# A change to a kernel

A Trainium2 kernel in raw Bass. Each change is traced through the code before it is run; then its result is given, and at the end why.

## The inputs

From the reference program:

~~~python
kernel_name = 'mk_macaron_d1_jaxref_r8_d34b66'
~~~

The reference program's inputs, by name, type and shape:

~~~text
L0_attn_hidden_states: float32 [1, 2048, 512]
L0_attn_Wq: float32 [4096, 512]
L0_attn_Wk: float32 [1024, 512]
L0_attn_Wv: float32 [1024, 512]
L0_attn_Wo: float32 [512, 4096]
L0_attn_Wg: float32 [4096, 512]
L0_attn_Win: float32 [32, 512]
L0_attn_dt_bias: float32 [32]
L0_attn_A_log_bias: float32 [32]
L0_attn_gnorm_w: float32 [128]
L0_ffn_router_weight: float32 [64, 512]
L0_ffn_router_bias: float32 [64]
L0_ffn_expert_bias: float32 [64, 512]
~~~

## The kernel

This version passes the check below. Parts that the changes do not touch are left out, as marked.

~~~python
from contextlib import ExitStack
import numpy as np
import concourse.bass as bass
from concourse import mybir
F32 = mybir.dt.float32
BF16 = mybir.dt.bfloat16
ALU = mybir.AluOpType
ACT = mybir.ActivationFunctionType
AX = mybir.AxisListType
P = 128
HID = 512
KT = HID // P
H, KVH = 32, 8
G = H // KVH
L = 2048
NCH = L // P
BLK = 4
TB = BLK * P
NB = L // TB
NE = 64
# ... lines 21 to 26 left out
NFILL = 2 + 2 * G
PEEL = 3
# ... lines 29 to 35 stand in the diff
LO_POOL = {n: HI[n][:1] for n in HI}
# ... lines 37 to 48 left out
def z_turn(n, last=False):
# ... lines 50 to 53 left out
    b, item = divmod(use, NFILL)
    return FILL_BANK[item] if b else (item + 2) % 3
def out_bank(n, last):
    return OUT_BANK_END[n] if last and n in OUT_BANK_END else OUT_BANK[(n + 2) % BLK]
# ... lines 58 to 61 left out
def build(nc, x, cos, sin, masks, wall, rwt, rb, eb2, wint, dtb, alog, gn, out):
    rows_dram = nc.dram_tensor("rows_dram", (NCH, KVH, GW), F32).ap()
    with ExitStack() as ctx:
        def sb(name, shape, dt=F32):
            return ctx.enter_context(nc.sbuf_tensor(name, shape, dt))
# ... lines 67 to 70 left out
            def at(self, g, idx):
                assert self.base + idx >= 0 or (isinstance(g, int) and g * self.per + self.base + idx >= 0), "waits are above zero"
                return g * self.per + (self.base + idx + 1)
        ACC = sb("ACC", [P, NCH, HID])
# ... lines 75 to 86 left out
        DT = sb("DT", [P, NCH * H])
        DCH = sb("DCH", [P, NCH * H])
        NG = sb("NG", [P, NCH * H])
        ROWS = sb("ROWS", [P, 2, GW])
        AFTER = sb("AFTER", [P, P])
        IDF = sb("IDF", [P, P])
        IDB = sb("IDB", [P, P], BF16)
        HALF = sb("HALF", [P, G])
        EPSC = sb("EPSC", [P, G])
        GNH = sb("GNH", [P, 1])
        RWT = sb("RWT", [P, KT, NE])
# ... lines 98 to 110 stand in the diff
            return BANK[1] if f < NB else BANK[3]
        def mix(f, i):
            return BANK[2 + i] if f < NB else BANK[(2, 6, 4, 5)[i]]
        def xn(f, i):
            return XN[:, f % 2, i, :] if f < NB else TXN[:, (f - NB) % 3, i, :]
        def xnt(f, i):
            return XNT[:, i, :] if f < NB else TXNT[:, i, :]
        def memory(stack, tensors):
            return [stack.enter_context(nc.sbuf_tensor(name, shape, dt)) for name, shape, dt in tensors]
# ... lines 120 to 126 stand in the diff
        WVF = sb("WVF", [P, G, P])
# ... lines 128 to 130 left out
        SS = sb("SS", [P, G])
# ... lines 132 to 165 left out
        out_free = Sem("out_free", NCH, free=1)
# ... lines 167 to 204 left out
        f_mv, f_ve, f_rstd, f_nmr = ([Sem(f"{n}{w}", 1) for w in range(2)] for n in ("f_mv", "f_ve", "f_rstd", "f_nmr"))
# ... lines 206 to 212 stand in the diff
        f_tp2, f_xth, f_xtl = (Sem(n, 4) for n in ("f_tp2", "f_xth", "f_xtl"))
        d_dot, d_x, d_abs, d_e, d_e2, d_g, d_cum, d_exp, d_wj, d_turned, d_rows = (Sem(n, 1) for n in (
            "d_dot", "d_x", "d_abs", "d_e", "d_e2", "d_g", "d_cum", "d_exp", "d_wj", "d_turned", "d_rows"))
        d_sent, after_ready = Sem("d_sent"), Sem("after_ready")
# ... lines 217 to 223 stand in the diff
        block = ctx.enter_context(nc.Block())
# ... lines 225 to 232 left out
        def tab(T, g, n):
            at = n % NCH * H + n // NCH * G
# ... lines 235 to 251 stand in the diff
                             else wall[bass.ds(g, 1), i].rearrange("a p n -> (a p) n")).then_inc(w_landed[i % 2].sem, 16)
            def load_rows(g, n):
                at = g + n // NCH
                if n >= 2:
                    sp.wait_ge(decay_ready.sem, decay_ready.at(g, n - 2))
# ... lines 257 to 270 left out
            def step(g, n, last):
                if not (last and n >= NCH - 3):
                    load_rows(g, n + 3)
                for i in weights_at(LOADS, n, last):
# ... lines 275 to 281 stand in the diff
                step(KVH - 1, n, True)
            for k in range(NB - 1):
                sp.wait_ge(f_acc.sem, f_acc.at(NB + k, 3))
                sp.dma_start(out[k], ACC[:, k * BLK:(k + 1) * BLK, :]).then_inc(out_sent.sem, 16)
            for i in range(BLK):
                if i < 2:
                    sp.wait_ge(f_acc.sem, f_acc.at(2 * NB - 1, i))
                else:
                    sp.wait_ge(f_end.sem, f_end.at(0, i - 2))
                sp.dma_start(out[NB - 1][:, i, :], ACC[:, (NB - 1) * BLK + i, :]).then_inc(out_sent.sem, 16)
            sp.wait_ge(out_sent.sem, 16 * (NB - 1 + BLK))
# ... lines 293 to 339 stand in the diff
                if 2 <= f < NB:
                    pe.wait_ge(f_xtl.sem, f_xtl.at(f - 2, i))
# ... lines 342 to 351 left out
        def act_turned(act, f, chunks=range(BLK)):
            for i in chunks:
                act.wait_ge(f_tp.sem, f_tp.at(f, i))
                if f > NB:
                    act.wait_ge(f_lg.sem, f_lg.at(f - 1, 0))
                nc.scalar.activation(xnt(f, i), (BANK[0] if f == NB else mix(f, i))[:, :], ACT.Copy).then_inc(f_xnt.sem, 1)
        def pe_logits(pe, f, chunks=range(BLK)):
# ... lines 359 to 367 left out
            if BLK - 1 in chunks:
# ... lines 369 to 374 stand in the diff
            for i in range(BLK):
                ins = nc.vector.max(MX[:, i, :], LG[:, i, :])
            ins.then_inc(f_mx.sem, 1)
            dve.wait_ge(f_mx.sem, f_mx.at(f, 0))
            nc.vector.tensor_scalar(NM[:, :], MX[:, :, 0], -1.0, None, ALU.mult).then_inc(f_nm.sem, 1)
            for i in range(BLK):
                ins = nc.vector.match_replace(MR[:, i, :], MX[:, i, :], LG[:, i, :], -3.0e38)
# ... lines 382 to 414 stand in the diff
            ins.then_inc(f_wt.sem, 1)
        def act_weights(act, f):
            act.wait_ge(f_wt.sem, f_wt.at(f, 0))
            nc.scalar.activation(WT[:, :, :], turned(f)[:, 0:256].bitcast(BF16).rearrange("p (b t) -> p b t", b=BLK),
                                 ACT.Copy).then_inc(f_wtc.sem, 1)
        def pe_mix(pe, f):
            pe.wait_ge(f_wtc.sem, f_wtc.at(f, 0))
# ... lines 422 to 445 stand in the diff
                                               ALU.mult, ALU.add).then_inc(f_ax.sem, 1)
        def pool_sum(pool, f, i):
            pool.wait_ge(f_ax.sem, f_ax.at(f, i))
            A = chunks_of(f)
            nc.gpsimd.tensor_tensor(A[:, i, :], A[:, i, :], xn(f, i), ALU.add).then_inc(f_acc.sem, 1)
        def dve_last(dve, f, chunks):
# ... lines 452 to 455 left out
            for i in chunks:
                dve.wait_ge(f_ax.sem, f_ax.at(f, i))
                dve.wait_ge(f_mix.sem, f_mix.at(f, i))
                nc.vector.tensor_tensor(A[:, i, :], A[:, i, :], mix(f, i)[:, :], ALU.add).then_inc(f_end.sem, 1)
        def pe_turn2(pe, f):
            for i in range(BLK):
# ... lines 462 to 468 stand in the diff
                pe.wait_ge(f_xtl.sem, f_xtl.at(f, i))
                tok = f * TB + i * P
                for k in range(KT):
                    ins = mm3(DOTS[:, (f * BLK + i) * H:(f * BLK + i + 1) * H],
                              XTH[:, k, tok:tok + P], XTL[:, k, tok:tok + P], WINH[:, k, :], WINL[:, k, :],
                              k == 0, k == KT - 1)
            ins.then_inc(d_dot.sem, 1)
        def act_turned2(act, f):
            for i in range(BLK):
                act.wait_ge(f_tp2.sem, f_tp2.at(f, i))
                nc.scalar.activation(XTH[:, :, f * TB + i * P:f * TB + (i + 1) * P],
                                     mix(f, i)[:, :].rearrange("p (k t) -> p k t", k=KT), ACT.Copy).then_inc(f_xth.sem, 1)
        def dve_turned2(dve, f):
            for i in range(BLK):
                dve.wait_ge(f_xth.sem, f_xth.at(f, i))
                tok = f * TB + i * P
# ... lines 485 to 529 stand in the diff
                ins = nc.tensor.matmul(B_T[:, j * BH:(j + 1) * BH], lhs, GF[:, f * BH:(f + 1) * BH], start=True, stop=True)
            ins.then_inc(d_cum.sem, 1)
        def act_sums(act, f):
            act.wait_ge(d_cum.sem, d_cum.at(f, 0))
            nc.scalar.activation(NG[:, f * BH:(f + 1) * BH], B_T[:, 0:BH], ACT.Copy, scale=-1.0)
            for j, dst in enumerate((EG, WJ, DCH)):
                ins = nc.scalar.activation(dst[:, f * BH:(f + 1) * BH], B_T[:, j * BH:(j + 1) * BH], ACT.Exp)
            ins.then_inc(d_exp.sem, 1)
        def pe_rows(pe, f):
            pe.wait_ge(d_exp.sem, d_exp.at(f, 0))
            if f:
                pe.wait_ge(d_rows.sem, d_rows.at(f - 1, 0))
            nc.tensor.transpose(B_T[:, 3 * BH:4 * BH], NG[:, f * BH:(f + 1) * BH], IDF[:, :]).then_inc(d_turned.sem, 1)
        def act_rows(act, f):
            act.wait_ge(d_turned.sem, d_turned.at(f, 0))
            nc.scalar.activation(NGT[:, f, :], B_T[:, 3 * BH:4 * BH], ACT.Copy).then_inc(d_rows.sem, 1)
        def pool_wj(pool, f):
            cols = slice(f * BH, (f + 1) * BH)
            pool.wait_ge(d_exp.sem, d_exp.at(f, 0))
            nc.gpsimd.tensor_tensor(WJ[:, cols], WJ[:, cols], DT[:, cols], ALU.mult).then_inc(d_wj.sem, 1)
        @block.tensor
# ... lines 551 to 573 stand in the diff
# ... lines 574 to 582 left out
            def fill(g, b, item, n, fresh, gw):
# ... lines 584 to 604 left out
                else:
                    t = t0 + (item - PG) * P
                    for k in range(KT):
# ... lines 608 to 610 left out
# ... lines 611 to 616 stand in the diff
# ... lines 617 to 669 left out
            def project_out(g, n, last=False):
# ... lines 671 to 681 left out
                for h in range(G):
# ... lines 683 to 686 left out
# ... lines 687 to 698 stand in the diff
            def step(g, n, last):
                b, s = divmod(n, BLK)
                def slot(x):
                    if x in filled(n, last):
                        fill(g, b + 1, filled(n, last)[x], n, b == NB - 1, g + 1)
                if not (last and n == NCH - 1):
# ... lines 705 to 710 stand in the diff
                    pe_turn(pe, NB, (n - NCH + 4,))
# ... lines 712 to 726 left out
                if last and n == NCH - 1:
# ... lines 728 to 734 stand in the diff
                step(KVH - 1, n, True)
# ... lines 736 to 751 left out
# ... lines 752 to 758 stand in the diff
            def split_hi(g, i):
                act.wait_ge(w_landed[i % 2].sem, g * (NPIECE // 2 * 16) + (i // 2 + 1) * 16)
                nc.scalar.activation(WH[:, i, :], STAGE[:, i % 2, :], ACT.Copy).then_inc(wh_ready.sem, 1)
# ... lines 762 to 792 left out
            def keys_hi(g, b):
                act.wait_ge(kt_full.sem, kt_full.at(g, b))
                act.wait_ge(cs_full.sem, cs_full.at(g, cs_event(4 * (b - 1) - 1)))
                nc.scalar.activation(KDH[:, b % 2, :], B_T[:, :], ACT.Copy).then_inc(kdh_ready.sem, 1)
# ... lines 797 to 808 left out
            def wv_hi(g, n):
                if n % NCH == NCH - 1:
                    return
                act.wait_ge(wvf_ready.sem, wvf_ready.at(g, cs_event(n)))
                act.wait_ge(cs_full.sem, cs_full.at(g, cs_event(n - 1)))
                nc.scalar.activation(WVH[:, :], WVF[:, :, :].rearrange("p h e -> p (h e)"), ACT.Copy).then_inc(wvh_ready.sem, 1)
# ... lines 815 to 820 left out
            def square(g, n):
# ... lines 822 to 826 left out
                for h in range(G):
                    ins = nc.scalar.activation(YF[:, h * P:(h + 1) * P], B_PV[:, h * P:(h + 1) * P], ACT.Square,
                                               scale=float(P) ** -0.5, accum_out=SS[:, h:h + 1])
                ins.then_inc(ss_ready.sem, 1)
            def zt_hi(g, n):
# ... lines 832 to 869 stand in the diff
# ... lines 870 to 875 left out
            def step(g, n, last):
# ... lines 877 to 908 left out
                if n:
# ... lines 910 to 916 stand in the diff
                if n % NCH == 2:
# ... lines 918 to 923 stand in the diff
                    slot("B")
# ... lines 925 to 930 stand in the diff
                    slot("C")
                if s == 1 and now:
                    slot("B")
# ... lines 934 to 946 stand in the diff
                step(KVH - 1, n, True)
# ... lines 948 to 956 stand in the diff
        @block.gpsimd
        def _(pool):
# ... lines 959 to 963 left out
            def split_lo(g, i):
                pool.wait_ge(wh_ready.sem, wh_ready.at(g, i))
                nc.gpsimd.tensor_tensor(WL[:, i, :], STAGE[:, i % 2, :], WH[:, i, :], ALU.subtract).then_inc(wl_of(i)[0].sem, 1)
# ... lines 967 to 1001 left out
            def inv_rms(g, n):
                pool.wait_ge(ss_ready.sem, ss_ready.at(g, n))
                nc.gpsimd.tensor_tensor(RM[:, :], SS[:, :], EPSC[:, :], ALU.add).then_inc(rm_ready.sem, 1)
                pool.wait_ge(rm_ready.sem, rm_ready.at(g, n))
                pool.wait_ge(z_ready.sem, z_ready.at(g, n - 1))
# ... lines 1007 to 1027 stand in the diff
            mask_rows(0, 0)
# ... lines 1029 to 1032 left out
            def step(g, n, last):
# ... lines 1034 to 1049 left out
                if s < 2 and now:
# ... lines 1051 to 1059 stand in the diff
                    wv_lo(g, n + 1)
# ... lines 1061 to 1068 left out
                if last and n == NCH - 2:
# ... lines 1070 to 1076 stand in the diff
                step(KVH - 1, n, True)
# ... lines 1078 to 1083 left out
        def _(dve):
# ... lines 1085 to 1113 stand in the diff
            def times_cos(g, b, j, use):
# ... lines 1115 to 1140 left out
            def keys_lo(g, b):
                dve.wait_ge(kdh_ready.sem, kdh_ready.at(g, b))
                dve.wait_ge(cs_full.sem, cs_full.at(g, cs_event(4 * (b - 1) - 1)))
                nc.vector.tensor_tensor(KDL[:, b % 2, :], B_T[:, :], KDH[:, b % 2, :], ALU.subtract).then_inc(turn_free.sem, 1)
# ... lines 1145 to 1204 left out
            def add_out(g, n, last=False):
                dve.wait_ge(out_full.sem, out_full.at(g, n))
                nc.vector.tensor_tensor(ACC[:, n % NCH, :], ACC[:, n % NCH, :], RING[out_bank(n, last)][:, :], ALU.add).then_inc(out_free.sem, 1)
            for item in range(NFILL):
                use = use_of(0, item)
                if item - 2 in (1, 2):
# ... lines 1211 to 1218 stand in the diff
                    silu2(0, 0, item - PG, use)
# ... lines 1220 to 1222 left out
            def step(g, n, last):
# ... lines 1224 to 1233 left out
                def next_lo():
                    for i in weights_at(LO_DVE, n, last):
# ... lines 1236 to 1241 stand in the diff
                    add(FILLS[0]["C"])
# ... lines 1243 to 1245 left out
                if s != 2 and n >= PEEL:
# ... lines 1247 to 1254 stand in the diff
                combine(g, n)
# ... lines 1256 to 1260 left out
                if s < 2 and now:
                    add(now["A"])
# ... lines 1263 to 1270 stand in the diff
                if s == 1 and n >= PEEL:
# ... lines 1272 to 1279 left out
                if n % NCH != 2:
# ... lines 1281 to 1287 stand in the diff
                step(KVH - 1, n, True)
# ... lines 1289 to 1310 left out
    masks = np.concatenate([(t[:, None] > t[None, :]), (t[:, None] <= t[None, :]), (t[:, None] == t[None, :])], 1).astype(f)
# ... lines 1312 to 1318 left out
    cos, sin, masks = constants()
# ... lines 1320 to 1332 left out
        "eb2": np.concatenate([a["expert_bias"]] * 2, 0), "wint": by_tile(a["Win"]), "dtb": rep(a["dt_bias"]),
# ... lines 1334 to 1342 left out
~~~

## The check

Each version is built for the chip and then run in the instruction-level simulator with its race detector on. The run must end, and the outputs must be finite and agree with the reference within bounds. A version can fail by a data race, a semaphore race, a deadlock, NaN or inf, wrong values, a read of memory that it has not written, or a refusal by the build. The simulator fills memory that was never written with NaN and refuses most reads of bytes that still belong to an earlier tile.

## Change 1, to the kernel above

~~~diff
--- before.py
+++ after.py
@@ -29,7 +29,7 @@
 FILLS = {0: {"A": 0, "B": 1, "C": 2}, 1: {"A": 3, "B": 4, "C": 5}, 2: {"A": 6, "B": 7}, 3: {"A": 8, "B": 9}}
 FILL_BANK = (0, 1, 2, 1, 0, 1, 2, 0, 2, 1)
 OUT_BANK = (0, 2, 1, 2)
-OUT_BANK_END = {10: 1, 11: 2, 12: 1, 13: 2, 14: 1, 15: 1}
+OUT_BANK_END = {10: 0, 11: 1, 12: 0, 13: 1, 14: 0, 15: 0}
 AFTER_FILL = {0: 3, 1: 2, 3: 2, 5: 2, 7: 3, 8: 2}
 AFTER_FILL_PEELED = {0: 3, 1: 3, 2: 3, 3: 2, 4: 4, 5: 2, 6: 4, 7: 3}
 HI = {9: (0, 1), 10: (2, 3), 11: (4, 5), 12: (6, 7), 13: (8, 9), 17: (10, 11), 18: (12, 13)}
@@ -98,13 +98,13 @@
         RB = sb("RB", [P, NE])
         EBH = sb("EBH", [P, HID], BF16)
         EBL = sb("EBL", [P, HID], BF16)
-        BS = sb("BS", [P, 2, BLK, 6])
-        MV = sb("MV", [P, 2, BLK, 2])
-        VE = sb("VE", [P, 2, BLK])
-        RSTD = sb("RSTD", [P, 2, BLK])
-        NMR = sb("NMR", [P, 2, BLK])
+        BS = sb("BS", [P, 2, 2, BLK, 6])
+        MV = sb("MV", [P, 2, 2, BLK, 2])
+        VE = sb("VE", [P, 2, 2, BLK])
+        RSTD = sb("RSTD", [P, 2, 2, BLK])
+        NMR = sb("NMR", [P, 2, 2, BLK])
         BANK = [ctx.enter_context(nc.psum_tensor(f"B{i}", [P, 512], F32)) for i in range(8)]
-        RING = (BANK[0], BANK[1], BANK[3])
+        RING = (BANK[1], BANK[3], BANK[0])
         B_S, B_PV, B_IN, B_CS, B_T = BANK[2], *BANK[4:8]
         LOGITS, DOTS = BANK[0], BANK[6]
         def turned(f):
@@ -120,7 +120,7 @@
         with ExitStack() as over:
             MASKS, ONES, DTB, ALOG, SPD, GF, NGT = memory(over, (
                 ("MASKS", [P, 3, P], F32), ("ONES", [P, P], F32), ("DTB", [P, H], F32), ("ALOG", [P, H], F32),
-                ("SPD", [P, 2, 7, BLK * H], F32), ("GF", [P, NCH * H], F32), ("NGT", [P, NB, P], F32)))
+                ("SPD", [P, 7, 2 * BLK * H], F32), ("GF", [P, NCH * H], F32), ("NGT", [P, NB, P], F32)))
         PF = sb("PF", [P, GW])
         PH = sb("PH", [P, 2, GW], BF16)
         PL = sb("PL", [P, 2, GW], BF16)
@@ -206,7 +206,7 @@
         f_bs, f_xn = ([Sem(f"{n}{w}", 4) for w in range(2)] for n in ("f_bs", "f_xn"))
         f_tp, f_xnt, f_lg, f_mx, f_mr, f_nm, f_ex = (Sem(n, k) for n, k in (
             ("f_tp", 4), ("f_xnt", 4), ("f_lg", 1), ("f_mx", 1), ("f_mr", 1), ("f_nm", 1), ("f_ex", 1)))
-        f_gate, f_l = Sem("f_gate", 9), Sem("f_l", 1)
+        f_gate, f_l, f_s8, f_ws = Sem("f_gate", 7), Sem("f_l", 1), Sem("f_s8", 1), Sem("f_ws", 1)
         f_wt, f_wtc, f_mix, f_ax, f_acc = (Sem(n, k) for n, k in (
             ("f_wt", 1), ("f_wtc", 1), ("f_mix", 4), ("f_ax", 4), ("f_acc", 4)))
         f_end = Sem("f_end", 4)
@@ -217,7 +217,8 @@
         d_series = Sem("d_series", 13)
         a_ready = Sem("a_ready")
         x_landed = [Sem(f"x_landed{i}") for i in range(NB)]
-        c_landed = Sem("c_landed")
+        x0_landed = [Sem(f"x0_landed{i}") for i in range(BLK)]
+        id_landed, router_landed, c_landed = Sem("id_landed"), Sem("router_landed"), Sem("c_landed")
         rope_landed = Sem("rope_landed")
         out_sent = Sem("out_sent")
         const_pool, const_dve, const_act = Sem("const_pool"), Sem("const_dve"), Sem("const_act")
@@ -235,17 +236,21 @@
             return T[:, at + g * G:at + (g + 1) * G] if isinstance(g, int) else T[:, bass.ds(g * G + at, G)]
         @block.sync
         def _(sp):
-            for k in range(NB):
+            for i in range(BLK):
+                sp.dma_start(ACC[:, i, :], x[0][:, i, :]).then_inc(x0_landed[i].sem, 16)
+            sp.dma_start(IDF[:, :], masks[:, 2 * P:3 * P]).then_inc(id_landed.sem, 16)
+            sp.dma_start(RWT[:, :, :], rwt).then_inc(router_landed.sem, 16)
+            sp.dma_start(RB[:, :], rb).then_inc(router_landed.sem, 16)
+            sp.dma_start(ACC[:, BLK:2 * BLK, :], x[1]).then_inc(x_landed[1].sem, 16)
+            for dst, src in ((MASKS[:, :, :], masks), (EBF[:, :], eb2), (WINF[:, :, :], wint), (DTB[:, :], dtb),
+                             (ALOG[:, :], alog), (GN[:, :], gn)):
+                sp.dma_start(dst, src).then_inc(c_landed.sem, 16)
+            for k in range(2, NB):
                 sp.dma_start(ACC[:, k * BLK:(k + 1) * BLK, :], x[k]).then_inc(x_landed[k].sem, 16)
-                if k == 0:
-                    for dst, src in ((MASKS[:, :, :], masks), (IDF[:, :], masks[:, 2 * P:3 * P]), (RWT[:, :, :], rwt),
-                                     (RB[:, :], rb), (EBF[:, :], eb2), (WINF[:, :, :], wint), (DTB[:, :], dtb),
-                                     (ALOG[:, :], alog), (GN[:, :], gn)):
-                        sp.dma_start(dst, src).then_inc(c_landed.sem, 16)
             sp.dma_start(COS[:, :], cos).then_inc(rope_landed.sem, 16)
             sp.dma_start(SIN[:, :], sin).then_inc(rope_landed.sem, 16)
             def load_piece(g, i, before):
-                if not (isinstance(g, int) and i < 2):
+                if g or i >= 2:
                     signal, k = wl_of((i - 2) % NPIECE)
                     sp.wait_ge(signal.sem, signal.at(before if i < 2 else g, k))
                 sp.dma_start(STAGE[:, i % 2, :], wall[g, i] if isinstance(g, int)
@@ -275,7 +280,7 @@
                     load_piece(g + 1 if n >= PEEL else g, i, g)
             for n in range(PEEL):
                 step(0, n, False)
-            with sp.Fori(0, KVH - 1) as g:
+            for g in range(KVH - 1):
                 for n in steps(False):
                     step(g, n, False)
             for n in steps(True):
@@ -293,47 +298,52 @@
         def chunks_of(f):
             return ACC[:, f % NB * BLK:(f % NB + 1) * BLK, :]
         def dve_stats(dve, w, f, chunks=range(BLK)):
-            if w == 0 and f < NB:
+            if w == 0 and 0 < f < NB:
                 dve.wait_ge(x_landed[f].sem, 16)
-            if w == 1:
-                dve.wait_ge(f_acc.sem, f_acc.at(f, 3))
-            if f:
-                dve.wait_ge(f_nmr[w].sem, f_nmr[w].at(f - 1, 0))
+            if f >= 2:
+                dve.wait_ge(f_nmr[w].sem, f_nmr[w].at(f - 2, 0))
             A = chunks_of(f)
             for i in chunks:
+                if w == 0 and f == 0:
+                    dve.wait_ge(x0_landed[i].sem, 16)
+                if w == 1:
+                    dve.wait_ge(f_acc.sem, f_acc.at(f, i))
                 if f >= NB:
                     dve.wait_ge(out_free.sem, out_free.at(KVH - 1, (f - NB) * BLK + i))
-                nc.vector.bn_stats(BS[:, w, i, :], A[:, i, :]).then_inc(f_bs[w].sem, 1)
+                nc.vector.bn_stats(BS[:, w, f % 2, i, :], A[:, i, :]).then_inc(f_bs[w].sem, 1)
             if BLK - 1 not in chunks:
                 return
             dve.wait_ge(f_bs[w].sem, f_bs[w].at(f, BLK - 1))
             for i in range(BLK):
-                ins = nc.vector.bn_aggr(MV[:, w, i, :], BS[:, w, i, :])
+                ins = nc.vector.bn_aggr(MV[:, w, f % 2, i, :], BS[:, w, f % 2, i, :])
             ins.then_inc(f_mv[w].sem, 1)
         def pool_rstd(pool, w, f):
             pool.wait_ge(f_mv[w].sem, f_mv[w].at(f, 0))
-            if f:
-                pool.wait_ge(f_xn[w].sem, f_xn[w].at(f - 1, 3))
-            nc.gpsimd.tensor_tensor(VE[:, w, :], MV[:, w, :, 1], EPSC[:, :], ALU.add)
-            nc.gpsimd.tensor_scalar(NMR[:, w, :], MV[:, w, :, 0], -1.0, None, ALU.mult).then_inc(f_ve[w].sem, 1)
+            if f >= 2:
+                pool.wait_ge(f_xn[w].sem, f_xn[w].at(f - 2, 3))
+            nc.gpsimd.tensor_tensor(VE[:, w, f % 2, :], MV[:, w, f % 2, :, 1], EPSC[:, :], ALU.add)
+            nc.gpsimd.tensor_scalar(NMR[:, w, f % 2, :], MV[:, w, f % 2, :, 0], -1.0, None, ALU.mult).then_inc(f_ve[w].sem, 1)
             pool.wait_ge(f_ve[w].sem, f_ve[w].at(f, 0))
-            nc.gpsimd.tensor_tensor(RSTD[:, w, :], VE[:, w, :], HALF[:, 0:BLK], ALU.pow).then_inc(f_rstd[w].sem, 1)
+            nc.gpsimd.tensor_tensor(RSTD[:, w, f % 2, :], VE[:, w, f % 2, :], HALF[:, 0:BLK], ALU.pow).then_inc(f_rstd[w].sem, 1)
             pool.wait_ge(f_rstd[w].sem, f_rstd[w].at(f, 0))
-            nc.gpsimd.tensor_tensor(NMR[:, w, :], NMR[:, w, :], RSTD[:, w, :], ALU.mult).then_inc(f_nmr[w].sem, 1)
+            nc.gpsimd.tensor_tensor(NMR[:, w, f % 2, :], NMR[:, w, f % 2, :], RSTD[:, w, f % 2, :], ALU.mult).then_inc(f_nmr[w].sem, 1)
         def act_normalise(act, w, f, chunks=range(BLK)):
             act.wait_ge(f_nmr[w].sem, f_nmr[w].at(f, 0))
             if w == 1:
-                act.wait_ge(f_ax.sem, f_ax.at(f, 3))
-            elif 2 <= f < NB:
-                act.wait_ge(f_tp2.sem, f_tp2.at(f - 2, 3))
+                act.wait_ge(f_lg.sem, f_lg.at(min(f + 1, NB - 1), 0))
+                if f:
+                    act.wait_ge(f_tp2.sem, f_tp2.at(f - 1, 3))
             elif f >= NB + 3:
                 act.wait_ge(f_acc.sem, f_acc.at(f - 3, 3))
             elif f >= NB:
                 act.wait_ge(ring_full.sem, ring_full.at(KVH - 1, use_of(NB - 1, NFILL - 1)))
+            elif f >= 2:
+                act.wait_ge(f_acc.sem, f_acc.at(f - 2, 3))
             A = chunks_of(f)
             for i in chunks:
-                nc.scalar.activation(xn(f, i), A[:, i, :], ACT.Identity, bias=NMR[:, w, i:i + 1],
-                                     scale=RSTD[:, w, i:i + 1]).then_inc(f_xn[w].sem, 1)
+                into = xnt(f, i) if w else xn(f, i)
+                nc.scalar.activation(into, A[:, i, :], ACT.Identity, bias=NMR[:, w, f % 2, i:i + 1],
+                                     scale=RSTD[:, w, f % 2, i:i + 1]).then_inc(f_xn[w].sem, 1)
         def pe_turn(pe, f, chunks=range(BLK)):
             for i in chunks:
                 pe.wait_ge(f_xn[0].sem, f_xn[0].at(f, i))
@@ -369,6 +379,8 @@
                 ins.then_inc(f_lg.sem, 1)
         def dve_gate(dve, f):
             dve.wait_ge(f_lg.sem, f_lg.at(f, 0))
+            if f == 0:
+                dve.wait_ge(router_landed.sem, 32)
             nc.vector.tensor_tensor(LG[:, :, :], LOGITS[:, 0:BLK * NE].rearrange("p (b e) -> p b e", b=BLK),
                                     RB[:, None, :].broadcast_to([P, BLK, NE]), ALU.add).then_inc(f_l.sem, 1)
             dve.wait_ge(f_l.sem, f_l.at(f, 0))
@@ -382,33 +394,31 @@
             ins.then_inc(f_mr.sem, 1)
             dve.wait_ge(f_mr.sem, f_mr.at(f, 0))
             nc.vector.tensor_tensor(MK[:, :, :], LG[:, :, :], MR[:, :, :], ALU.not_equal).then_inc(f_gate.sem, 1)
+            dve.wait_ge(f_ex.sem, f_ex.at(f, 0))
+            nc.vector.reciprocal(RC[:, :], SUM[:, :]).then_inc(f_gate.sem, 1)
             dve.wait_ge(f_gate.sem, f_gate.at(f, 0))
-            dve.wait_ge(f_ex.sem, f_ex.at(f, 0))
-            nc.vector.tensor_reduce(SUM[:, :], EX[:, :, :], AX.X, ALU.add).then_inc(f_gate.sem, 1)
             nc.vector.tensor_tensor(WU[:, :, :], MK[:, :, :], EX[:, :, :], ALU.mult).then_inc(f_gate.sem, 1)
             dve.wait_ge(f_gate.sem, f_gate.at(f, 1))
-            nc.vector.reciprocal(RC[:, :], SUM[:, :]).then_inc(f_gate.sem, 1)
-            dve.wait_ge(f_gate.sem, f_gate.at(f, 2))
-            nc.vector.tensor_reduce(S8[:, :], WU[:, :, :], AX.X, ALU.add).then_inc(f_gate.sem, 1)
+            nc.vector.tensor_scalar(HRC[:, :], RC[:, :], 0.5, None, ALU.mult).then_inc(f_gate.sem, 1)
             dve.wait_ge(f_gate.sem, f_gate.at(f, 3))
-            nc.vector.tensor_scalar(HRC[:, :], RC[:, :], 0.5, None, ALU.mult).then_inc(f_gate.sem, 1)
-            dve.wait_ge(f_gate.sem, f_gate.at(f, 5))
             nc.vector.tensor_tensor(WN[:, :, :], WU[:, :, :], HRC[:, :, None].broadcast_to([P, BLK, NE]), ALU.mult).then_inc(f_gate.sem, 1)
-            nc.vector.tensor_tensor(WS[:, f % 2, :], S8[:, :], HRC[:, :], ALU.mult)
-            dve.wait_ge(f_gate.sem, f_gate.at(f, 6))
+            dve.wait_ge(f_gate.sem, f_gate.at(f, 4))
             if f:
                 dve.wait_ge(f_wt.sem, f_wt.at(f - 1, 0))
             nc.vector.tensor_copy(WHL[:, :, 0:NE], WN[:, :, :]).then_inc(f_gate.sem, 1)
-            dve.wait_ge(f_gate.sem, f_gate.at(f, 7))
+            dve.wait_ge(f_gate.sem, f_gate.at(f, 5))
             nc.vector.tensor_tensor(WHL[:, :, NE:2 * NE], WN[:, :, :], WHL[:, :, 0:NE], ALU.subtract).then_inc(f_gate.sem, 1)
+            nc.vector.tensor_reduce(S8[:, :], WU[:, :, :], AX.X, ALU.add).then_inc(f_s8.sem, 1)
+            dve.wait_ge(f_s8.sem, f_s8.at(f, 0))
+            nc.vector.tensor_tensor(WS[:, f % 2, :], S8[:, :], HRC[:, :], ALU.mult).then_inc(f_ws.sem, 1)
         def act_exp(act, f):
             act.wait_ge(f_nm.sem, f_nm.at(f, 0))
             act.wait_ge(f_l.sem, f_l.at(f, 0))
             for i in range(BLK):
-                ins = nc.scalar.activation(EX[:, i, :], LG[:, i, :], ACT.Exp, bias=NM[:, i:i + 1])
+                ins = nc.scalar.activation(EX[:, i, :], LG[:, i, :], ACT.Exp, bias=NM[:, i:i + 1], accum_out=SUM[:, i:i + 1])
             ins.then_inc(f_ex.sem, 1)
         def pe_weights(pe, f):
-            pe.wait_ge(f_gate.sem, f_gate.at(f, 8))
+            pe.wait_ge(f_gate.sem, f_gate.at(f, 6))
             WTP = turned(f)[:, 0:256].bitcast(BF16)
             for i in range(BLK):
                 ins = nc.tensor.transpose(WTP[:, i * P:(i + 1) * P], WHL[:, i, :], IDB[:, :])
@@ -422,24 +432,15 @@
             for i in range(BLK):
                 if (f + 1) % NB:
                     pe.wait_ge(f_xnt.sem, f_xnt.at(f + 1, i))
+                elif f < NB:
+                    pe.wait_ge(f_xtl.sem, f_xtl.at(f - 1, i))
                 if f == 2 * NB - 1:
                     pe.wait_ge(f_ax.sem, f_ax.at(f - 1, i))
                 nc.tensor.matmul(mix(f, i)[:, :], WT[:, i, :], EBH[:, :], start=True, stop=False)
                 nc.tensor.matmul(mix(f, i)[:, :], WT[:, i, :], EBL[:, :], start=False, stop=True).then_inc(f_mix.sem, 1)
-        def dve_add(dve, f):
-            A = chunks_of(f)
-            for i in range(BLK):
-                dve.wait_ge(f_ax.sem, f_ax.at(f, i))
-                dve.wait_ge(f_mix.sem, f_mix.at(f, i))
-                nc.vector.tensor_tensor(A[:, i, :], A[:, i, :], mix(f, i)[:, :], ALU.add).then_inc(f_acc.sem, 1)
-        def dve_scaled(dve, f):
-            A = chunks_of(f)
-            dve.wait_ge(f_xn[0].sem, f_xn[0].at(f, 3))
-            for i in range(BLK):
-                nc.vector.scalar_tensor_tensor(A[:, i, :], xn(f, i), WS[:, f % 2, i:i + 1], A[:, i, :],
-                                               ALU.mult, ALU.add).then_inc(f_ax.sem, 1)
         def dve_mixed(dve, f, chunks=range(BLK)):
             dve.wait_ge(f_xn[0].sem, f_xn[0].at(f, 3))
+            dve.wait_ge(f_ws.sem, f_ws.at(f, 0))
             for i in chunks:
                 dve.wait_ge(f_mix.sem, f_mix.at(f, i))
                 nc.vector.scalar_tensor_tensor(xn(f, i), xn(f, i), WS[:, f % 2, i:i + 1], mix(f, i)[:, :],
@@ -462,7 +463,7 @@
                 pe.wait_ge(f_xn[1].sem, f_xn[1].at(f, i))
                 pe.wait_ge(f_acc.sem, f_acc.at(f, i))
                 for k in range(KT):
-                    ins = nc.tensor.transpose(mix(f, i)[:, k * P:(k + 1) * P], XN[:, f % 2, i, k * P:(k + 1) * P], IDF[:, :])
+                    ins = nc.tensor.transpose(mix(f, i)[:, k * P:(k + 1) * P], XNT[:, i, k * P:(k + 1) * P], IDF[:, :])
                 ins.then_inc(f_tp2.sem, 1)
         def pe_dt(pe, f):
             for i in range(BLK):
@@ -485,45 +486,47 @@
                 nc.vector.tensor_tensor(XTL[:, :, tok:tok + P], mix(f, i)[:, :].rearrange("p (k t) -> p k t", k=KT),
                                         XTH[:, :, tok:tok + P], ALU.subtract).then_inc(f_xtl.sem, 1)
         BH = BLK * H
-        SPX, SPA, SPE, SP2, SPR, SPS, SPY = (SPD[:, :, i, :] for i in range(7))
+        SPX, SPA, SPE, SP2, SPR, SPS, SPY = (SPD[:, i, :] for i in range(7))
         def by_head(T):
-            return T[:, None, :].broadcast_to([P, BLK, H])
+            return T[:, None, :].broadcast_to([P, 2 * BLK, H])
         def rows(ap):
-            return ap.rearrange("p (c h) -> p c h", c=BLK)
-        def dve_dt_in(dve, f):
-            dve.wait_ge(d_dot.sem, d_dot.at(f, 0))
-            nc.vector.tensor_tensor(rows(SPX[:, f % 2]), rows(DOTS[:, f * BH:(f + 1) * BH]), by_head(DTB), ALU.add).then_inc(d_x.sem, 1)
-            dve.wait_ge(d_x.sem, d_x.at(f, 0))
-            nc.vector.scalar_tensor_tensor(SPA[:, f % 2], SPX[:, f % 2], -1.0, SPX[:, f % 2], ALU.mult, ALU.max).then_inc(d_abs.sem, 1)
-        def act_dt_exp(act, f):
-            act.wait_ge(d_abs.sem, d_abs.at(f, 0))
-            nc.scalar.activation(SPE[:, f % 2], SPA[:, f % 2], ACT.Exp, scale=-1.0).then_inc(d_e.sem, 1)
-        def dve_dt(dve, f):
-            dve.wait_ge(d_e.sem, d_e.at(f, 0))
-            nc.vector.tensor_scalar(SP2[:, f % 2], SPE[:, f % 2], 2.0, None, ALU.add).then_inc(d_e2.sem, 1)
-            dve.wait_ge(d_e2.sem, d_e2.at(f, 0))
-            nc.vector.reciprocal(SPR[:, f % 2], SP2[:, f % 2]).then_inc(d_series.sem, 1)
-            x_, e, r, y, p, s = (T[:, f % 2] for T in (SPX, SPE, SPR, SPY, SP2, SPS))
-            cols = slice(f * BH, (f + 1) * BH)
-            dve.wait_ge(d_series.sem, d_series.at(f, 0))
-            nc.vector.tensor_tensor(s, e, r, ALU.mult).then_inc(d_series.sem, 1)
-            nc.vector.tensor_scalar(x_, x_, 0.0, None, ALU.max)
-            dve.wait_ge(d_series.sem, d_series.at(f, 1))
-            nc.vector.tensor_tensor(y, s, s, ALU.mult).then_inc(d_series.sem, 1)
-            dve.wait_ge(d_series.sem, d_series.at(f, 2))
-            nc.vector.tensor_scalar(p, y, 1.0 / 17, None, ALU.mult).then_inc(d_series.sem, 1)
+            return ap.rearrange("p (c h) -> p c h", c=2 * BLK)
+        def pair(T, q):
+            return T[:, 2 * q * BH:2 * (q + 1) * BH]
+        def dve_dt_in(dve, q):
+            dve.wait_ge(d_dot.sem, d_dot.at(2 * q + 1, 0))
+            nc.vector.tensor_tensor(rows(SPX), rows(pair(DOTS, q)), by_head(DTB), ALU.add).then_inc(d_x.sem, 1)
+            dve.wait_ge(d_x.sem, d_x.at(q, 0))
+            nc.vector.scalar_tensor_tensor(SPA, SPX, -1.0, SPX, ALU.mult, ALU.max).then_inc(d_abs.sem, 1)
+        def act_dt_exp(act, q):
+            act.wait_ge(d_abs.sem, d_abs.at(q, 0))
+            if q:
+                act.wait_ge(d_g.sem, d_g.at(q - 1, 0))
+            nc.scalar.activation(SPE, SPA, ACT.Exp, scale=-1.0).then_inc(d_e.sem, 1)
+        def dve_dt(dve, q):
+            dve.wait_ge(d_e.sem, d_e.at(q, 0))
+            nc.vector.tensor_scalar(SP2, SPE, 2.0, None, ALU.add).then_inc(d_e2.sem, 1)
+            dve.wait_ge(d_e2.sem, d_e2.at(q, 0))
+            nc.vector.reciprocal(SPR, SP2).then_inc(d_series.sem, 1)
+            dve.wait_ge(d_series.sem, d_series.at(q, 0))
+            nc.vector.tensor_tensor(SPS, SPE, SPR, ALU.mult).then_inc(d_series.sem, 1)
+            nc.vector.tensor_scalar(SPX, SPX, 0.0, None, ALU.max)
+            dve.wait_ge(d_series.sem, d_series.at(q, 1))
+            nc.vector.tensor_tensor(SPY, SPS, SPS, ALU.mult).then_inc(d_series.sem, 1)
+            dve.wait_ge(d_series.sem, d_series.at(q, 2))
+            nc.vector.tensor_scalar(SP2, SPY, 1.0 / 17, None, ALU.mult).then_inc(d_series.sem, 1)
             for i, d in enumerate((15, 13, 11, 9, 7, 5, 3)):
-                dve.wait_ge(d_series.sem, d_series.at(f, 3 + i))
-                nc.vector.scalar_tensor_tensor(p, p, 1.0 / d, y, ALU.add, ALU.mult).then_inc(d_series.sem, 1)
-            dve.wait_ge(d_series.sem, d_series.at(f, 10))
-            nc.vector.scalar_tensor_tensor(p, p, 1.0, s, ALU.add, ALU.mult).then_inc(d_series.sem, 1)
-            dve.wait_ge(d_series.sem, d_series.at(f, 11))
-            nc.vector.scalar_tensor_tensor(DT[:, cols], p, 2.0, x_, ALU.mult, ALU.add).then_inc(d_series.sem, 1)
-            dve.wait_ge(d_series.sem, d_series.at(f, 12))
+                dve.wait_ge(d_series.sem, d_series.at(q, 3 + i))
+                nc.vector.scalar_tensor_tensor(SP2, SP2, 1.0 / d, SPY, ALU.add, ALU.mult).then_inc(d_series.sem, 1)
+            dve.wait_ge(d_series.sem, d_series.at(q, 10))
+            nc.vector.scalar_tensor_tensor(SP2, SP2, 1.0, SPS, ALU.add, ALU.mult).then_inc(d_series.sem, 1)
+            dve.wait_ge(d_series.sem, d_series.at(q, 11))
+            nc.vector.scalar_tensor_tensor(pair(DT, q), SP2, 2.0, SPX, ALU.mult, ALU.add).then_inc(d_series.sem, 1)
+            dve.wait_ge(d_series.sem, d_series.at(q, 12))
             dve.wait_ge(a_ready.sem, 1)
-            nc.vector.scalar_tensor_tensor(rows(GF[:, cols]), rows(DT[:, cols]), -1.0, by_head(ALOG), ALU.mult, ALU.mult).then_inc(d_g.sem, 1)
+            nc.vector.scalar_tensor_tensor(rows(pair(GF, q)), rows(pair(DT, q)), -1.0, by_head(ALOG), ALU.mult, ALU.mult).then_inc(d_g.sem, 1)
         def pe_sums(pe, f):
-            pe.wait_ge(d_g.sem, d_g.at(f, 0))
+            pe.wait_ge(d_g.sem, d_g.at(f // 2, 0))
             if f:
                 pe.wait_ge(d_rows.sem, d_rows.at(f - 1, 0))
             for j, lhs in enumerate((TRIF, LTF, ONES[:, :])):
@@ -551,23 +554,6 @@
         def _(pe):
             for signal in (cs_full, inter_full, intra_full, kt_full, zt_full, out_full):
                 pe.sem_inc(signal.sem, signal.free)
-            pe.wait_ge(const_dve.sem, 6)
-            pe.wait_ge(const_act.sem, 2)
-            pe_turn(pe, 0)
-            pe_logits(pe, 0)
-            for k in range(NB):
-                if k + 1 < NB:
-                    pe_turn(pe, k + 1)
-                if k >= 2:
-                    pe_sums(pe, k - 2)
-                pe_weights(pe, k)
-                pe_mix(pe, k)
-                if k >= 2:
-                    pe_rows(pe, k - 2)
-                if k + 1 < NB:
-                    pe_logits(pe, k + 1)
-                pe_turn2(pe, k)
-                pe_dt(pe, k)
             def wkt(piece, k):
                 return WH[:, piece, k * P:(k + 1) * P], WL[:, piece, k * P:(k + 1) * P]
             def bank_free(g, n, item, use):
@@ -611,6 +597,28 @@
                         ins = mm3(out_bank[:, :], XTH[:, k, t:t + P], XTL[:, k, t:t + P], WH[:, PG + k, :], WL[:, PG + k, :],
                                   k == 0, k == KT - 1)
                 ins.then_inc(ring_full.sem, 1)
+            pe.wait_ge(id_landed.sem, 16)
+            pe_turn(pe, 0)
+            pe.wait_ge(router_landed.sem, 32)
+            pe_logits(pe, 0)
+            pe_turn(pe, 1)
+            pe.wait_ge(const_dve.sem, 6)
+            pe.wait_ge(const_act.sem, 2)
+            for k in range(NB):
+                if k:
+                    pe_turn2(pe, k - 1)
+                pe_weights(pe, k)
+                if 1 <= k < NB - 1:
+                    pe_turn(pe, k + 1)
+                pe_mix(pe, k)
+                if k + 1 < NB:
+                    pe_logits(pe, k + 1)
+                if k:
+                    pe_dt(pe, k - 1)
+                if k == NB - 1:
+                    pe.wait_ge(f_l.sem, f_l.at(NB - 1, 0))
+                    for item in range(2):
+                        fill(0, 0, item, None, True, 0)
             def turn_keys(g, b):
                 if b:
                     pe.wait_ge(turn_free.sem, turn_free.at(g, k_turn(b) - 1))
@@ -687,12 +695,15 @@
                     c = slice(h * P, (h + 1) * P)
                     ins = mm3(into[:, :], ZTH[:, n % 2, c], ZTL[:, n % 2, c], WH[:, PO + h, :], WL[:, PO + h, :], h == 0, h == G - 1)
                 ins.then_inc(out_full.sem, 1)
-            for item in range(NFILL):
+            pe_turn2(pe, NB - 1)
+            pe_dt(pe, NB - 1)
+            pe_sums(pe, 0)
+            for item in range(2, NFILL):
                 fill(0, 0, item, None, True, 0)
-                if item in (0, 4):
-                    pe_sums(pe, NB - 2 + item // 4)
-                if item in (1, 5):
-                    pe_rows(pe, NB - 2 + item // 4)
+                if item % 2 == 0:
+                    pe_rows(pe, item // 2 - 1)
+                elif item < NFILL - 1:
+                    pe_sums(pe, item // 2)
             pe.wait_ge(d_rows.sem, d_rows.at(NB - 1, 0))
             turn_keys(0, 0)
             scores(0, 0)
@@ -705,6 +716,7 @@
                     scores(g, n + 1)
                 slot("A")
                 if last and n == NCH - 3:
+                    pe.wait_ge(out_free.sem, out_free.at(g, 2 * BLK + 1))
                     pe_turn(pe, NB, (0,))
                 read_state(g, n)
                 if last and n in (NCH - 3, NCH - 2):
@@ -728,7 +740,7 @@
                     pe_logits(pe, NB, (1, 2, 3))
             for n in range(PEEL):
                 step(0, n, False)
-            with pe.Fori(0, KVH - 1) as g:
+            for g in range(KVH - 1):
                 for n in steps(False):
                     step(g, n, False)
             for n in steps(True):
@@ -752,7 +764,10 @@
         def _(act):
             for signal in (decay_ready, ph_ready, qh_ready, ss_ready, sth_ready, wvh_ready):
                 act.sem_inc(signal.sem, signal.free)
-            act.wait_ge(c_landed.sem, 16 * 9)
+            act_normalise(act, 0, 0)
+            act_turned(act, 0)
+            act_normalise(act, 0, 1)
+            act.wait_ge(c_landed.sem, 16 * 6)
             nc.scalar.activation(EBH[:, :], EBF[:, :], ACT.Copy).then_inc(const_act.sem, 1)
             nc.scalar.activation(WINH[:, :, :], WINF[:, :, :], ACT.Copy).then_inc(const_act.sem, 1)
             nc.scalar.activation(ALOG[:, :], ALOG[:, :], ACT.Exp).then_inc(a_ready.sem, 1)
@@ -832,38 +847,38 @@
                 act.wait_ge(zt_full.sem, zt_full.at(g, n))
                 act.wait_ge(out_full.sem, out_full.at(g, n - 2))
                 nc.scalar.activation(ZTH[:, n % 2, :], B_T[:, :], ACT.Copy, scale=GNH[:, 0:1]).then_inc(zth_ready.sem, 1)
-            act_normalise(act, 0, 0)
-            act_turned(act, 0)
-            act_normalise(act, 0, 1)
             for k in range(NB):
                 act_exp(act, k)
-                if k + 1 < NB:
+                if k:
+                    act_normalise(act, 1, k - 1)
+                    act_turned2(act, k - 1)
+                if k == 0:
+                    act_turned(act, 1)
+                act_weights(act, k)
+                if 1 <= k < NB - 1:
                     act_turned(act, k + 1)
-                act_weights(act, k)
-                if k >= 1:
-                    act_dt_exp(act, k - 1)
-                if k >= 2:
-                    act_sums(act, k - 2)
-                    act_rows(act, k - 2)
-                if k:
-                    for i in range(3 * k - 2, 3 * k):
-                        split_hi(0, i)
-                split_hi(0, 3 * k)
-                act_normalise(act, 1, k)
-                act_turned2(act, k)
+                for i in (2 * k, 2 * k + 1):
+                    split_hi(0, i)
                 if k + 2 < NB:
                     act_normalise(act, 0, k + 2)
-            act_dt_exp(act, NB - 1)
+            act_dt_exp(act, 0)
+            act_normalise(act, 1, NB - 1)
+            act_turned2(act, NB - 1)
             for item in range(NFILL):
                 use = use_of(0, item)
+                if item >= 2:
+                    if item % 2 == 0:
+                        act_sums(act, item // 2 - 1)
+                    else:
+                        act_rows(act, item // 2 - 1)
                 if item < PV_:
                     swap(0, 0, item, use)
+                if item == 1:
+                    act_dt_exp(act, 1)
+                    for i in (2 * NB, 2 * NB + 1):
+                        split_hi(0, i)
                 if 0 < item <= PV_:
                     hi(0, 0, item - 1)
-                if item in (0, 4):
-                    act_sums(act, NB - 2 + item // 4)
-                if item in (1, 5):
-                    act_rows(act, NB - 2 + item // 4)
                 if item == PV_:
                     values(0, 0, use)
                 elif item > PV_:
@@ -910,7 +925,8 @@
                     zt_hi(g, n - 1)
                 if s == 1 and now:
                     hi(g, b + 1, back["C"])
-                if nxt:
+                ending = last and n >= NCH - BLK
+                if nxt and not ending:
                     wv_hi(g, n + 1)
                 if n == 0:
                     act.wait_ge(d_sent.sem, 16 * NB)
@@ -918,6 +934,8 @@
                     next_weights()
                 square(g, n)
                 state_hi(g, n)
+                if nxt and ending:
+                    wv_hi(g, n + 1)
                 if n % NCH != 2:
                     next_weights()
                 if s >= 2 and now:
@@ -925,6 +943,8 @@
                 if s == 0 and now:
                     slot("B")
                     hi(g, b + 1, now["A"])
+                if s == 2 and now:
+                    keys_hi(g, b + 1)
                 if not (last and n >= NCH - 2):
                     decay(g, n + 2)
                 if s == 0 and now:
@@ -934,13 +954,11 @@
                     hi(g, b + 1, now["A"])
                 if s == 1 and now:
                     slot("C")
-                if s == 2 and now:
-                    keys_hi(g, b + 1)
                 if last and n == NCH - 2:
                     act_turned(act, NB, (3,))
             for n in range(PEEL):
                 step(0, n, False)
-            with act.Fori(0, KVH - 1) as g:
+            for g in range(KVH - 1):
                 for n in steps(False):
                     step(g, n, False)
             for n in steps(True):
@@ -948,9 +966,11 @@
             act_normalise(act, 0, NB + 1)
             zt_hi(KVH - 1, NCH - 1)
             for f in range(NB, 2 * NB):
-                if f + 1 < 2 * NB:
+                if f == NB:
                     act_turned(act, f + 1)
                 act_exp(act, f)
+                if NB < f < 2 * NB - 1:
+                    act_turned(act, f + 1)
                 act_weights(act, f)
                 if f + 2 < 2 * NB:
                     act_normalise(act, 0, f + 2)
@@ -1007,21 +1027,25 @@
                 nc.gpsimd.tensor_tensor(RR[:, :], RM[:, :], HALF[:, :], ALU.pow).then_inc(rr_ready.sem, 1)
             pool_rstd(pool, 0, 0)
             pool_rstd(pool, 0, 1)
+            pool_rstd(pool, 0, 2)
+            pool_rstd(pool, 0, 3)
             for k in range(NB):
-                if k >= 2:
-                    pool_wj(pool, k - 2)
-                for i in range(max(3 * k - 2, 0), 3 * k + 1):
+                for i in range(BLK):
+                    pool_sum(pool, k, i)
+                pool_rstd(pool, 1, k)
+                pool.wait_ge(f_s8.sem, f_s8.at(min(k + 1, NB - 1), 0))
+                for i in (2 * k, 2 * k + 1):
                     split_lo(0, i)
-                pool_rstd(pool, 1, k)
-                if k + 2 < NB:
-                    pool_rstd(pool, 0, k + 2)
             pool.wait_ge(rope_landed.sem, 32)
             for item in range(PV_):
                 times_sin(0, 0, item)
-                if item in (0, 4):
-                    pool_wj(pool, NB - 2 + item // 4)
+                if item == 1:
+                    for i in (2 * NB, 2 * NB + 1):
+                        split_lo(0, i)
                 if item in (1, 4):
                     lo(0, 0, item - 1)
+            for f in range(NB):
+                pool_wj(pool, f)
             lo(0, 0, PV_ - 1)
             pool.wait_ge(d_wj.sem, d_wj.at(NB - 1, 0))
             pool.wait_ge(after_ready.sem, 1)
@@ -1051,9 +1075,12 @@
                     sine("A")
                 if n % NCH == 2:
                     next_lo()
+                if s == 2:
+                    inv_rms(g, n)
                 if not (last and n >= NCH - 2):
                     mask_rows(g, n + 2)
-                inv_rms(g, n)
+                if s != 2:
+                    inv_rms(g, n)
                 if s == 0 and now:
                     sine("B")
                 if nxt:
@@ -1070,7 +1097,7 @@
                     pool_rstd(pool, 0, NB + 1)
             for n in range(PEEL):
                 step(0, n, False)
-            with pool.Fori(0, KVH - 1) as g:
+            for g in range(KVH - 1):
                 for n in steps(False):
                     step(g, n, False)
             for n in steps(True):
@@ -1085,29 +1112,29 @@
             for signal in (ql2_ready, p_ready, qf_ready, out_free, z_ready, inter_read, st_ready, stl_ready):
                 dve.sem_inc(signal.sem, signal.free)
             dve_stats(dve, 0, 0)
-            dve.wait_ge(c_landed.sem, 16 * 9)
+            dve_stats(dve, 0, 1)
+            dve.wait_ge(c_landed.sem, 16 * 6)
             nc.vector.tensor_copy(IDB[:, :], MASKS[:, 2, :]).then_inc(const_dve.sem, 1)
             nc.vector.tensor_scalar(AFTER[:, :], TRIF, -FAR, FAR, ALU.mult, ALU.add).then_inc(after_ready.sem, 1)
             nc.vector.memset(ONES[:, :], 1.0).then_inc(const_dve.sem, 1)
             nc.vector.tensor_scalar(GNH[:, :], GN[:, :], 0.5, None, ALU.mult).then_inc(const_dve.sem, 1)
+            dve_stats(dve, 0, 2)
+            dve_gate(dve, 0)
             dve.wait_ge(const_act.sem, 2)
             nc.vector.tensor_tensor(EBL[:, :], EBF[:, :], EBH[:, :], ALU.subtract).then_inc(const_dve.sem, 1)
             nc.vector.tensor_tensor(WINL[:, :, :], WINF[:, :, :], WINH[:, :, :], ALU.subtract).then_inc(const_dve.sem, 2)
-            dve_stats(dve, 0, 1)
-            for k in range(NB):
+            dve_stats(dve, 0, 3)
+            dve_mixed(dve, 0)
+            dve_stats(dve, 1, 0)
+            for k in range(1, NB):
                 dve_gate(dve, k)
-                if k:
-                    dve_dt_in(dve, k - 1)
-                dve_scaled(dve, k)
-                dve_add(dve, k)
+                dve_turned2(dve, k - 1)
+                dve_mixed(dve, k)
+                if k == NB - 1:
+                    dve_dt_in(dve, 0)
                 dve_stats(dve, 1, k)
-                if k:
-                    dve_dt(dve, k - 1)
-                if k + 2 < NB:
-                    dve_stats(dve, 0, k + 2)
-                dve_turned2(dve, k)
-            dve_dt_in(dve, NB - 1)
-            dve_dt(dve, NB - 1)
+            dve_dt(dve, 0)
+            dve_turned2(dve, NB - 1)
             dve.wait_ge(rope_landed.sem, 32)
             def rotated(j):
                 return QF[:, j - 1, :] if j else KF[:, :]
@@ -1211,8 +1238,12 @@
                     q_lo(0, 0, item - 2)
                 if item < PV_:
                     times_cos(0, 0, item, use)
+                if item == 1:
+                    dve_dt_in(dve, 1)
                 if 0 < item <= PV_:
                     add_sin(0, 0, item - 1, use - 1)
+                if item == 1:
+                    dve_dt(dve, 1)
                 if item == PV_:
                     v_lo(0, 0, use)
                 elif item > PV_:
@@ -1236,6 +1267,8 @@
                         w_lo(g + 1 if n >= PEEL else g, i)
                 def add(item):
                     add_sin(g, b + 1, item, use(item))
+                if s == 3 and now:
+                    keys_lo(g, b + 1)
                 if nxt:
                     decayed(g, n + 1)
                 if s == 1 and now:
@@ -1247,8 +1280,6 @@
                     add_out(g, n - 3, last)
                 if s == 1 and now:
                     q_lo(g, b + 1, FILLS[0]["B"])
-                if s == 3 and now:
-                    keys_lo(g, b + 1)
                 scale_inter(g, n)
                 if now:
                     slot("A")
@@ -1263,8 +1294,8 @@
                 state_lo(g, n)
                 if last and BLK + 2 <= n < 2 * BLK + 2:
                     dve_stats(dve, 0, NB, (n - BLK - 2,))
-                if last and 2 * BLK + 2 <= n < 3 * BLK + 2:
-                    dve_stats(dve, 0, NB + 1, (n - 2 * BLK - 2,))
+                if last and 2 * BLK + 2 <= n < 3 * BLK:
+                    dve_stats(dve, 0, NB + 1, (2 * (n - 2 * BLK - 2), 2 * (n - 2 * BLK - 2) + 1))
                 if last and n == NCH - 1:
                     add_out(g, NCH - 3, True)
                 gated(g, n)
@@ -1281,7 +1312,7 @@
                     next_lo()
             for n in range(PEEL):
                 step(0, n, False)
-            with dve.Fori(0, KVH - 1) as g:
+            for g in range(KVH - 1):
                 for n in steps(False):
                     step(g, n, False)
             for n in steps(True):
~~~

### Trace

1. Hunks, in order.
 - `OUT_BANK_END` and `RING` are permuted: ring slots 0, 1, 2 become BANK 1, 3, 0.
 - `BS/MV/VE/RSTD/NMR` gain a parity axis `f % 2`. `SPD` becomes seven rows of `2 * BLK * H`.
 - `f_gate` goes from 9 to 7, with new `f_s8` and `f_ws`.
 - Load semaphores are split into `x0_landed`, `id_landed`, `router_landed` and `c_landed`, and the loads are reordered. `Fori` becomes a Python loop on every engine, and `load_piece` tests `g or i >= 2`.
 - `dve_stats`, `pool_rstd` and `act_normalise` use parity, and w = 1 now writes `XNT`.
 - `dve_gate` is reordered, and `SUM` comes from `accum_out`.
 - `pe_mix` gains an `f_xtl` wait. `dve_add` and `dve_scaled` are removed. `pe_turn2` reads `XNT`.
 - The dt series works on pairs `q` of blocks, reading `DOTS` in BANK[6].
 - The front schedules of PE, ACT, Pool and DVE are rewritten. Fill items 0 and 1 move into `k == NB - 1`.
 - The steady steps move `keys_hi`, `keys_lo`, `wv_hi` and `inv_rms`. The tail stats of block NB + 1 run in pairs.

2. Gate counts. The increments are MK 0, RC 1, WU 2, HRC 3, WN 4, WHL high 5, WHL low 6, which makes seven. WU waits for MK and `f_ex`. HRC waits for index 1. WN waits for index 3, which also covers WU. PE waits for index 6. S8 reads WU after index 3 has been met, and `WS` waits for `f_s8`. Can ACT overwrite `EX` or `SUM` early? `act_exp(f + 1)` waits for `f_l(f + 1)`, which DVE issues after it has met index 3 of block f, and that covers RC and WU. Closed.

3. Load semaphores. The `c_landed` list has six DMAs, matching `16 * 6`. `router_landed` has two DMAs, 32. Each of these waits asks for its semaphore's full total. PE's `const_dve` wait of 6 is met by 1 + 1 + 1 + 1 + 2. `IDF` is covered by `id_landed`. `IDB`, first used in `pe_weights`, comes after the wait of 6. Closed.

4. `XNT` holds two things. `act_normalise(act, 1, 0)` waits for `f_lg.at(1, 0)`, so the reads of logits 1 are over. Block 1's normalise waits for `f_lg` of 2 and `f_tp2(0)`. `act_turned(2)` waits for `f_tp(2)`, and PE issues that transpose after `pe_turn2(0)`; matmuls start and complete in program order. Block 3's normalise asks `min(4, 3)` = 3. Closed.

5. `XN` reuse. `act_normalise(0, 2)` waits for `f_acc.at(0, 3)`, the Pool sum that is the last reader of block 0's slot. Block 3 waits for `f_acc.at(1, 3)`. In the tail f = 5 takes the `ring_full` arm and f ≥ 7 the `f_acc` arm. Closed.

6. Does the front deadlock? At k = 0 DVE runs gate 0 before EBL. That gate needs `act_exp(0)`, which ACT reaches after its two constant copies. PE needs `const_dve` 6, which DVE issues after gate 0 and `const_act` 2. Pool's wait for `f_s8(1)` needs gate 1, hence logits 1, hence `f_xnt(1)` from ACT. ACT then waits for `f_acc(0, 3)`, and Pool issues that before its `f_s8` wait. At k = 1, pieces 2 and 3 need `split_lo(0)` and `split_lo(1)`, which depend on gate 1 after `act_exp(1)`, already issued. k = 2 has the same shape with `f_xnt(2)` issued before the splits. At k = 3 `min(k + 1, NB - 1)` is 3, which is produced. No cycle.

7. Fill items 0 and 1 at k = 3. Item 0 uses slot 2 = BANK[0], the logits bank, and is held by `f_l.at(3, 0)`. Item 1 uses slot 0 = BANK[1], which held WTP; `pe_mix(3)` has waited for `f_wtc`. Item 2 uses BANK[3] after `pe_dt(3)`, which waits for `f_xtl(3, i)`. Closed.

8. `DOTS` = BANK[6]. Each block has 128 fp32 columns, so all four blocks share the single 2 KiB bank. `pe_dt` writes block f there with only this wait: `pe.wait_ge(f_xtl.sem, f_xtl.at(f, i))`. `dve_dt_in(dve, q)` reads columns 0 to 255 for q = 0 after `d_dot.at(1, 0)`. Where is it issued? In DVE's loop at k = 3, after `dve_turned2(2)` and `dve_mixed(3)`.

9. PE at k = 3 runs turn2(2), weights(3), mix(3), dt(2), then the fills. `pe_dt(2)` writes BANK[6] columns 256 to 383 once `f_xtl(2, i)` is reached. DVE signals those before mixed(3), so they do not hold PE until `dve_dt_in(0)` has read. In the other direction, `dve_dt_in(0)` wants `d_dot` for block 1 only. Its predecessor mixed(3) waits for `f_mix(3, 3)`, which PE issues before `pe_dt(2)`.

10. Could another edge order the pair? To put the DVE read first, PE would need a signal from DVE issued after `dve_dt_in(0)`. Between mix(3) and dt(2) PE waits only for `f_xtl(2)`. To put the write first, DVE would need `d_dot(2)`, and `d_x` is local to DVE. After mix(3) both are free to run together: PE writes and VectorE reads the same bank and all four quadrants. The old order issued `dve_dt_in(k - 1)` before `dve_stats(1, k)`, on which `f_xn[1](k)` and then `pe_turn2(k)` and `pe_dt(k)` depended. The new order breaks that chain. The Trainium skill's PSUM page counts disjoint columns of one bank × quadrant as a collision. The finding stands.

11. Pair 1: `dve_dt_in(1)` waits for `d_dot(3)`, the last write. `pe_dt(3)` waits for `f_xtl(3)`, issued by DVE after `dve_dt(0)`. Only block 2 against pair 0 is open. `d_series` has 1 + 1 + 1 + 1 + 7 + 1 + 1 = 13 increments. `SPE` reuse waits for `d_g(0)`. Fine.

12. Tail: stats for f = 5 take chunks 0, 1 at n = 10 and 2, 3 at n = 11. The rows are 4 to 7, already added by `add_out`. BANK[0] for `pe_turn(NB, (0,))` is held by `out_free` index 9: `OUT_BANK[(9 + 2) % 4]` = 2, which is BANK[0]. Outputs 10 to 15 use slots 0 and 1, the same BANK[1] and BANK[3] as before. The deciding fill lines are partly left out, and nothing printed contradicts this.

13. Forecast: the front's counts and cycles close. The access left open is VectorE's read of BANK[6] in `dve_dt_in(0)` against the matmuls of `pe_dt(2)`, with no ordering in either direction. A detector that holds PSUM by bank should report it as a data race. The remaining doubt is whether it flags disjoint columns that do not overlap in simulated time.

Verdict before the run: it fails with a data race (chance of passing: 24 in 100).

### Result

The version failed with a data race.

~~~text
PsumBankConflict: PSUM bank conflict (core 0): DVE READ(B6) and the earlier PE WRITE(B6) both use PSUM bank 6, partitions 0-31, and nothing orders them: the earlier instruction is PE instruction #346 and engine DVE is only synchronized with PE instructions through #320.
Prior Instruction I-1034 :  PE Matmult out=[dt.float32@B6_set+320:[[512, 128], [1, 32]]] in=[dt.bfloat16@WINL_set:[[128, 128], [1, 32]], dt.bfloat16@XTH_set+1280:[[8192, 128], [1, 128]]] start_tensor_calc=False stop_tensor_calc=False tile_size=(128, 128) tile_position=(0, 0) 
Current Instruction I-23546 : DVE TensorTensor wait:S[d_dot]>=2 out=[dt.float32@SPD_set:[[1792, 128], [1, 256]]] in=[dt.float32@B6_set:[[512, 128], [1, 256]], dt.float32@DTB_set:[[32, 128], [0, 8], [1, 32]]] op=AluOpType.add  update:S[d_x]++1
~~~

## Trying a fix

Steps 8 to 10 found it: PE #346 is `pe_dt(2)`, chunk 2 (column 320), and `d_dot>=2` covers blocks 0 and 1 only. The read of pair 0 must count block 2's signal; `pe_dt(3)` already follows `f_xtl(3)`, issued after `dve_dt(0)`.

~~~diff
--- before.py
+++ after.py
@@ -495,5 +495,5 @@
             return T[:, 2 * q * BH:2 * (q + 1) * BH]
         def dve_dt_in(dve, q):
-            dve.wait_ge(d_dot.sem, d_dot.at(2 * q + 1, 0))
+            dve.wait_ge(d_dot.sem, d_dot.at(min(2 * q + 2, NB - 1), 0))
             nc.vector.tensor_tensor(rows(SPX), rows(pair(DOTS, q)), by_head(DTB), ALU.add).then_inc(d_x.sem, 1)
             dve.wait_ge(d_x.sem, d_x.at(q, 0))
~~~

Pair 0 now waits for `d_dot` 3 and pair 1 still for 4, so every matmul into BANK[6] is ordered before or after each read. No cycle appears: `pe_dt(2)` needs `f_xtl(2)`, which DVE signals before `dve_mixed(3)` and `dve_dt_in(0)`, and `pe_mix(3)` needs nothing later from DVE. The remaining risk is a second fault in the rewritten steady steps or tail, whose bank waits are partly left out. Chance of passing: 77 in 100.

The patched version passed the check.

The run confirms that one changed wait orders the pair and that no cycle follows; the patched version was not run on a chip. The patch cures the fault, with no hunk of the change undone. It fixes the order as `pe_dt(2)` before `dve_dt_in(0)`. By the code, a wait for `d_x` ahead of `pe_dt(2)` would order the pair the other way, so the try's "must count block 2's signal" is too strong; that wait was not run. The forecast's "every matmul into BANK[6]" is read from the code for `pe_dt`; later users rest partly on left-out lines.

## Why change 1 failed

The deciding rule, in the message and the Trainium skill's PSUM page: two engines in one bank × quadrant must be ordered, disjoint columns included. By that page an overlap on the chip raises `PSUM_COLLISION` and can give the reader wrong data (not run). Before the change, DVE issued `dve_dt_in(dve, k - 1)` ahead of `dve_turned2(dve, k)`, on whose `f_xtl` the writes of block k wait.

The trace in hindsight. Steps 8 to 10 decided it, and the message shows the pair they name, inside the column range given in step 9.

Step 13's doubt is settled for disjoint columns: they are flagged. The message names a missing order and gives no times, so it does not show whether the two overlapped in simulated time. Step 11's claim that block 3 was already ordered agrees with the code, and the patched version passes with no further wait there. Step 12 rested partly on left-out fill lines; step 7 also leaned on the partly printed bank choice. The patched version passing, with both places unchanged, supports them in the simulator only.

To carry over. When reads of a PSUM tensor are batched over several blocks or moved later, list every access that another engine makes to the same bank and quadrant, such as the matmuls of later blocks, and find an order to each, in either direction, even where the columns are disjoint.
